# A change to a kernel

A Trainium2 kernel in Tile. Each change is traced through the code before it is run; then its result is given, and at the end why.

## The kernel

This version passes the check below. Parts that the changes do not touch are left out, as marked.

~~~python
from contextlib import ExitStack
import concourse.bass as bass
import concourse.tile as tile
from concourse import mybir
from concourse._compat import with_exitstack
from concourse.masks import make_identity
F32 = mybir.dt.float32
I32 = mybir.dt.int32
BF16 = mybir.dt.bfloat16
AF = mybir.ActivationFunctionType
OP = mybir.AluOpType
AX = mybir.AxisListType
PSUM = bass.MemoryType.PSUM
DRAM = bass.MemoryType.DRAM
P = 128
# ... lines 16 to 19 left out
def kernel_body(
    ctx: ExitStack,
    tc: tile.TileContext,
    x: bass.AP,
    src: bass.AP,
    dst: bass.AP,
    edge_type: bass.AP,
    node_type: bass.AP,
    Wk: bass.AP,
    bk: bass.AP,
    Wq: bass.AP,
    bq: bass.AP,
    Wv: bass.AP,
    bv: bass.AP,
    Wa: bass.AP,
    ba: bass.AP,
    rel_pri: bass.AP,
    rel_att: bass.AP,
    rel_msg: bass.AP,
    skip: bass.AP,
    ln_g: bass.AP,
    ln_b: bass.AP,
    gW: bass.AP,
    att_src: bass.AP,
    att_dst: bass.AP,
    g_bias: bass.AP,
    gamma: bass.AP,
    beta: bass.AP,
    out: bass.AP,
):
    nc = tc.nc
    N, D = x.shape
    E = src.shape[0]
    T = Wk.shape[0]
    R, H = rel_pri.shape
    DK = D // H
    FC = D // P
    BN = P - 2
    NB = -(-N // BN)
    LAST = N - (NB - 1) * BN
    NJ = 7
# ... lines 61 to 68 left out
    assert D == 256 and H == 4 and DK == 64 and R < 7 and N < 8191 - BN
    assert WHOLE + 1 == NJ and NB <= 50 and REST <= 14 * P and NT % G == 0 and TC <= P and SL * SC == EL
    pers = ctx.enter_context(tc.tile_pool(name="pers", bufs=1))
    dram = ctx.enter_context(tc.tile_pool(name="dram", bufs=1, space=DRAM))
    key_d = dram.tile([1, EL + 2], F32, name="key_d")
    dst_d = dram.tile([1, EL + 2], F32, name="dst_d")
    row_d = dram.tile([1, EL], BF16, name="row_d")
    prev_d = dram.tile([1, EL], F32, name="prev_d")
    next_d = dram.tile([1, EL], F32, name="next_d")
    wprev_d = dram.tile([1, NT], F32, name="wprev_d")
    wnext_d = dram.tile([1, NT], F32, name="wnext_d")
    prev0_d = dram.tile([1, EL], F32, name="prev0_d")
    next0_d = dram.tile([1, EL], F32, name="next0_d")
# ... lines 82 to 88 stand in the diff
    AV = D + 2
    def dap(t, offset, ap):
        a = t[:, :]
        return bass.AP(tensor=a.tensor, offset=a.offset + offset, ap=ap)
    def bcast(a, n, parts=P):
        return bass.AP(tensor=a.tensor, offset=a.offset, ap=[[0, parts], [1, n]])
    ident = pers.tile([P, P], F32, name="ident")
    make_identity(nc, ident)
    ones = pers.tile([P, P], F32, name="ones")
    nc.vector.memset(ones, 1.0)
    ipart_i = pers.tile([P, 1], I32, name="ipart_i")
    nc.gpsimd.iota(ipart_i, pattern=[[0, 1]], base=0, channel_multiplier=1)
    ipart = pers.tile([P, 1], F32, name="ipart")
    nc.vector.tensor_copy(ipart, ipart_i)
    ifree_i = pers.tile([P, P], I32, name="ifree_i")
    nc.gpsimd.iota(ifree_i, pattern=[[1, P]], base=0, channel_multiplier=0)
    ifree = pers.tile([P, P], F32, name="ifree")
    nc.vector.tensor_copy(ifree, ifree_i)
# ... lines 107 to 109 left out
    same = pers.tile([P, NT], F32, name="same")
    start = pers.tile([P, NT, 2], BF16, name="start")
    blk = pers.tile([1, NT], I32, name="blk")
    idx = pers.tile([P, NT, 2], I32, name="idx")
# ... lines 114 to 118 left out
    def norm_stats(pool, a, tag):
        st = pool.tile([P, nc.vector.BN_STATS_DIM], F32, name="st_" + tag)
        nc.vector.bn_stats(out=st, in_=a)
        mv = pool.tile([P, nc.vector.BN_AGGR_DIM], F32, name="mv_" + tag)
        nc.vector.bn_aggr(out=mv, in_=st)
        rs = pool.tile([P, 1], F32, name="rs_" + tag)
        nc.scalar.activation(rs, mv[:, 1:2], AF.Sqrt, bias=eps_t)
        nc.vector.reciprocal(rs, rs)
        return mv[:, 0:1], rs
    def rows_of(b):
        return LAST if b == NB - 1 else BN
    def load_rows(t, a, b):
        n = rows_of(b)
        nc.sync.dma_start(t[1 : n + 1], a[b * BN : b * BN + n, :])
    def store_rows(a, b, t, eng=None):
        n = rows_of(b)
        (eng or nc.sync).dma_start(a[b * BN : b * BN + n, :], t[1 : n + 1])
    def load_types(pool, b):
        t = pool.tile([P, P], I32, name="ntype")
        n = rows_of(b)
        nc.gpsimd.memset(t, -1)
        nc.sync.dma_start(
            t[:, 1 : n + 1], bass.AP(tensor=node_type.tensor, offset=node_type.offset + b * BN, ap=[[0, P], [1, n]])
        )
        oh = pool.tile([T, P], F32, name="ntype_oh")
        nc.vector.tensor_scalar(oh, t[:T], ipart[:T], None, op0=OP.is_equal)
        return t, oh
    def by_type(pool, psum, a, nt, tag):
        ps = psum.tile([P, FC, P], F32, name="nps")
        for c in range(FC):
            nc.tensor.transpose(ps[:, c, :], a[:, c * P : (c + 1) * P], ident)
        m = pool.tile([P, T, FC, P], F32, name=tag)
        for t in range(T):
            nc.vector.scalar_tensor_tensor(
                m[:, t], nt[:, None, :].to_broadcast([P, FC, P]), float(t), ps, op0=OP.is_equal, op1=OP.mult
            )
        return m
    def linear_rows(ps, m, W, oh, bias):
        for t in range(T):
            for c in range(FC):
                nc.tensor.matmul(ps, m[:, t, c, :], W[:, t, c, :], start=(t == 0 and c == 0), stop=False)
# ... lines 160 to 167 stand in the diff
    C = G
    NC = NT // C
    cont = l0c.tile([P, NC], F32, name="cont")
    target = l0c.tile([P, NC], F32, name="target")
    with ExitStack() as st:
        scores = st.enter_context(tc.tile_pool(name="scorep", bufs=1))
        sbig = st.enter_context(tc.tile_pool(name="sbig", bufs=1))
        swork = st.enter_context(tc.tile_pool(name="swork", bufs=2))
        nconst = st.enter_context(tc.tile_pool(name="nconst", bufs=1))
        nwork = st.enter_context(tc.tile_pool(name="nwork", bufs=2))
        ps_t = st.enter_context(tc.tile_pool(name="ps_t", bufs=1, space=PSUM))
        ps_n = st.enter_context(tc.tile_pool(name="ps_n", bufs=6, space=PSUM))
        W = NJ * P
        RR = 50
        full_rest = REST // P
        def load_edges(a, fill, name):
            t = sbig.tile([P, NJ, P], I32, name=name, tag=name)
            nc.gpsimd.memset(t[:, NJ - 1, :], fill)
            nc.sync.dma_start(
                t[:, :WHOLE, :].rearrange("q j p -> q (j p)"),
                bass.AP(tensor=a.tensor, offset=a.offset, ap=[[WHOLE * P, P], [1, WHOLE * P]]),
            )
            o = a.offset + WHOLE * P * P
            nc.sync.dma_start(
                t[RR : RR + full_rest, NJ - 1, :], bass.AP(tensor=a.tensor, offset=o, ap=[[P, full_rest], [1, P]])
            )
            n = REST - full_rest * P
            if n:
                nc.sync.dma_start(
                    t[RR + full_rest : RR + full_rest + 1, NJ - 1, :n],
                    bass.AP(tensor=a.tensor, offset=o + full_rest * P, ap=[[n, 1], [1, n]]),
                )
            return t
        NONE = 8191
        dst_s = load_edges(dst, NONE, "dst_s")
        typ_s = load_edges(edge_type, 7, "typ_s")
        src_s = load_edges(src, 0, "src_s")
        def load_w(pool, W, name):
            t = pool.tile([P, T, FC, D], F32, name=name)
            for i in range(T):
                nc.scalar.dma_start(t[:, i], W[i].rearrange("(c p) o -> p c o", p=P))
            return t
        def load_b(pool, b, name):
# ... lines 211 to 218 stand in the diff
            rows = slice((h % 2) * DK, (h % 2 + 1) * DK)
            nc.scalar.dma_start(ra_s[rows, h // 2], rel_att[:, h].rearrange("r d e -> d r e"))
            nc.scalar.dma_start(rm_s[rows, h // 2], rel_msg[:, h].rearrange("r d e -> d r e"))
        pri = nconst.tile([P, R, H], F32, name="pri")
        nc.scalar.dma_start(pri.rearrange("p r h -> p (r h)"), bcast(rel_pri, R * H))
        nc.vector.tensor_scalar(pri, pri, 1.0 / float(DK) ** 0.5, None, op0=OP.mult)
        for h in range(H):
            rows = slice((h % 2) * DK, (h % 2 + 1) * DK)
            nc.vector.tensor_tensor(
                ra_s[rows, h // 2], ra_s[rows, h // 2], pri[rows, :, h : h + 1].to_broadcast([DK, R, DK]), op=OP.mult
            )
        ntr_i = sbig.tile([NB, P], I32, name="ntr_i")
        nc.gpsimd.memset(ntr_i, -1)
        nc.sync.dma_start(
            ntr_i[: NB - 1, 1 : BN + 1],
            bass.AP(tensor=node_type.tensor, offset=node_type.offset, ap=[[BN, NB - 1], [1, BN]]),
        )
        nc.sync.dma_start(
            ntr_i[NB - 1 : NB, 1 : LAST + 1],
            bass.AP(tensor=node_type.tensor, offset=node_type.offset + (NB - 1) * BN, ap=[[LAST, 1], [1, LAST]]),
        )
        ntr = sbig.tile([NB, P], F32, name="ntr")
        nc.vector.tensor_copy(ntr, ntr_i)
        nt_c = ps_n.tile([P, NB], F32, name="nps")
        nc.tensor.transpose(nt_c, ntr, ident[:NB, :NB])
        sk = sbig.tile([P, T], F32, name="sk")
        nc.sync.dma_start(sk, bcast(skip, T))
        nc.scalar.activation(sk, sk, AF.Sigmoid)
        nc.vector.memset(alpha, 0.0)
        for t in range(T):
            one = swork.tile([P, NB], F32, name="one")
# ... lines 250 to 294 stand in the diff
            dst_f = sbig.tile([P, NJ, P], F32, name="dst_f", tag="dst_f")
            nc.vector.tensor_copy(dst_f, dst_s)
            past = sbig.tile([P, NB + 1], F32, name="past")
            flat = dst_f.rearrange("q j p -> q (j p)")
            for b in range(NB):
                if b % 2:
                    junk = sort_s[:, 0, :]
                    nc.vector.tensor_scalar(
                        junk, flat, float(b * BN), 0.0, op0=OP.is_ge, op1=OP.add, accum_out=past[:, b : b + 1]
                    )
                else:
                    junk = sort_s[:, 1, :]
                    edge = swork.tile([P, 1], F32, name="edge", bufs=4)
                    nc.gpsimd.memset(edge, 0.5 - b * BN)
                    nc.scalar.activation(junk, flat, AF.Sign, bias=edge, accum_out=past[:, b : b + 1])
            nc.vector.tensor_scalar(past[:, 0:NB:2], past[:, 0:NB:2], float(W), 0.5, op0=OP.add, op1=OP.mult)
            nc.vector.tensor_scalar(past[:, NB:], dst_f[:, NJ - 1, 0:1], 0.0, None, op0=OP.mult)
            num_ps = ps_n.tile([NB, 2], F32, name="nps")
            nc.tensor.matmul(num_ps[:, 0:1], past[:, 0:NB], ones[:, 0:1], start=True, stop=True)
            nc.tensor.matmul(num_ps[:, 1:2], past[:, 1:], ones[:, 0:1], start=True, stop=True)
            num = sbig.tile([NB, 2], F32, name="num")
            nc.vector.tensor_copy(num, num_ps)
            last = sbig.tile([NB, 1], F32, name="last")
            nc.vector.tensor_scalar(last, ipart[:NB], float(NB - 1), float(P * W - E), op0=OP.is_equal, op1=OP.mult)
            nc.vector.tensor_add(num[:, 1:2], num[:, 1:2], last)
            npad = sbig.tile([NB, 1], I32, name="npad")
            nc.vector.tensor_sub(npad, num[:, 0:1], num[:, 1:2])
            nc.vector.tensor_scalar(npad, npad, P - 1, None, op0=OP.bitwise_and)
            nc.vector.tensor_scalar(npad, npad, -1.0, float(P), op0=OP.mult, op1=OP.add)
            nc.vector.tensor_scalar(npad, npad, P - 1, None, op0=OP.bitwise_and)
            npad_f = sbig.tile([NB, 1], F32, name="npad_f")
            nc.vector.tensor_copy(npad_f, npad)
            fill = sbig.tile([NB, 1], F32, name="fill")
            nc.vector.tensor_scalar(fill, ipart[:NB], float(BN), float(BN - 1 - NONE), op0=OP.mult, op1=OP.add)
            inside = sbig.tile([NB, P], F32, name="inside")
            nc.vector.tensor_scalar(inside, ifree[:NB], npad_f, fill, op0=OP.is_lt, op1=OP.mult)
            nc.vector.tensor_scalar(dst_s[:NB, NJ - 1, :], inside, float(NONE), None, op0=OP.add)
            B = [sort_s[:, i, :].rearrange("q (j p) -> q j p", p=P) for i in range(2)]
            A = [sort_s[:, 2, :], sbig.tile([P, W], F32, name="cols1", tag="cols1")]
            word = B[0].bitcast(I32)
# ... lines 335 to 338 left out
            nc.vector.memset(A[1][:, NT:], 1.0)
            place = sbig.tile([P, P], I32, name="place")
            nc.gpsimd.iota(place, pattern=[[1, P]], base=0, channel_multiplier=P)
            gray = sbig.tile([P, P], I32, name="gray")
            nc.vector.tensor_scalar(gray, place, 1, None, op0=OP.logical_shift_right)
            nc.vector.tensor_tensor(gray, gray, place, op=OP.bitwise_xor)
            tile_no = sbig.tile([P, W], I32, name="tile_no", tag="tile_no")
            nc.gpsimd.iota(tile_no, pattern=[[1, W]], base=0, channel_multiplier=0)
            gray_t = sbig.tile([P, W], I32, name="gray_t", tag="gray_t")
            nc.vector.tensor_scalar(gray_t, tile_no, 1, None, op0=OP.logical_shift_right)
            nc.vector.tensor_tensor(gray_t, gray_t, tile_no, op=OP.bitwise_xor)
            def sign(a, bit, shape, name):
                m = swork.tile(shape, I32, name=name, bufs=1)
                nc.vector.tensor_scalar(m, a, bit, 31, op0=OP.logical_shift_right, op1=OP.logical_shift_left)
# ... lines 353 to 375 left out
            def turn(parts):
                ps = ps_t.tile([P, 8 * P], F32, name="turn")
                for j in range(NJ):
                    nc.tensor.transpose(ps[:, j * P : (j + 1) * P], parts(j), ident)
                return ps[:, :W]
            first = swork.tile([P, P], I32, name="sign_r", bufs=1)
            nc.vector.tensor_scalar(first, place, 2, None, op0=OP.bitwise_xor)
            nc.vector.tensor_scalar(first, first, 1, 31, op0=OP.logical_shift_right, op1=OP.logical_shift_left)
            nc.vector.tensor_tensor(word, word, first[:, None, :].to_broadcast([P, NJ, P]), op=OP.bitwise_xor)
            now = 0
            for k in range(1, 8):
                for bit in range(k - 1, -1, -1):
                    in_rows(B[1 - now], B[now], 1 << bit)
                    now = 1 - now
                if k < 7:
                    word = B[now].bitcast(I32)
                    m = sign(gray, k, [P, P], "sign_r")
                    nc.vector.tensor_tensor(word, word, m[:, None, :].to_broadcast([P, NJ, P]), op=OP.bitwise_xor)
                if k in (4, 6):
                    yield
            for k in range(8, 18):
                yield
                ps = turn(lambda j: B[now][:, j, :])
                if k == 17:
                    nc.vector.tensor_scalar(gray_t, tile_no, 512, None, op0=OP.bitwise_xor)
                m = sign(gray_t, k - 8, [P, W], "sign_c")
                nc.vector.tensor_tensor(A[0].bitcast(I32), ps.bitcast(I32), m, op=OP.bitwise_xor)
                now = 0
                for bit in range(k - 8, -1, -1):
                    in_cols(A[1 - now], A[now], 1 << bit)
                    now = 1 - now
                yield
                ps = turn(lambda j: A[now][:, j * P : (j + 1) * P])
                ps = ps.rearrange("q (j s p) -> q j s p", s=2, p=P // 2)
                high = B[1].rearrange("q j (s p) -> q j s p", s=2)[:, :, 1, :]
                nc.vector.tensor_copy(high, ps[:, :, 1, :])
                v = B[0].rearrange("q j (s p) -> q j s p", s=2)
                nc.vector.tensor_tensor(v[:, :, 0, :], ps[:, :, 0, :], high, op=OP.min)
                nc.vector.tensor_tensor(v[:, :, 1, :], ps[:, :, 0, :], high, op=OP.max)
                now = 0
                for bit in range(5, -1, -1):
                    in_rows(B[1 - now], B[now], 1 << bit)
                    now = 1 - now
            def block_of(a, name):
                o = sbig.tile(list(a.shape), I32, name=name, tag="block")
                nc.vector.tensor_scalar(o, a, 1, None, op0=OP.logical_shift_right)
                nc.vector.tensor_scalar(o, o, 4162.0, None, op0=OP.mult)
                nc.vector.tensor_scalar(o, o, 18, None, op0=OP.logical_shift_right)
                nc.vector.tensor_scalar(o, o, float(NB - 1), None, op0=OP.min)
                return o
            def node_in_block(o, d, b, r):
                nc.vector.scalar_tensor_tensor(o, b, -float(BN), d, op0=OP.mult, op1=OP.add)
                far = sbig.tile(list(o.shape), F32, name="far", tag="far")
                nc.vector.tensor_scalar(far, r, 7.0, 1000.0, op0=OP.is_equal, op1=OP.mult)
# ... lines 430 to 433 left out
            ps = turn(lambda j: B[now][:, j, :])
            wr = B[now].rearrange("q j p -> q (j p)").bitcast(I32)
            wc = A[0][:, :NT].bitcast(I32)
            nc.vector.tensor_copy(A[0], ps)
            def field(w, shift, mask, shape, name, tag):
                o = sbig.tile(shape, I32, name=name, tag=tag)
                nc.vector.tensor_scalar(o, w, shift, mask, op0=OP.logical_shift_right, op1=OP.bitwise_and)
                return o
            edge_t = sbig.tile([1, 1], F32, name="edge_t")
# ... lines 443 to 454 left out
            key_i = sbig.tile([P, W], I32, name="key_i", tag="dst_s")
            nc.vector.tensor_scalar(key_i, wr, 13, None, op0=OP.logical_shift_right)
            key_f = sbig.tile([P, W], F32, name="key_f", tag="typ_s")
            nc.vector.tensor_copy(key_f, key_i)
            store(key_d, 1, key_f)
            other = sbig.tile([P, W], F32, name="other", tag="src_s")
            nc.vector.memset(other, 0.0)
            dr = field(wr, 16, NONE, [P, W], "dr", "dst_f")
            drf = sbig.tile([P, W], F32, name="drf", tag="cols1")
            rr = field(wr, 13, 7, [P, W], "rr", "tile_no")
            dlr = sbig.tile([P, W], F32, name="dlr", tag="gray_t")
            far = node_in_block(dlr, dr, block_of(dr, "br"), rr)
            nc.vector.scalar_tensor_tensor(drf, far, 16.0, dr, op0=OP.mult, op1=OP.add)
            store(dst_d, 1, drf)
# ... lines 469 to 475 stand in the diff
                (dst_d, drf, 0, prev_d, wprev_d),
                (dst_d, drf, 2, next_d, wnext_d),
            )):
# ... lines 479 to 485 stand in the diff
                nc.vector.tensor_reduce(whole, other.rearrange("q (j p) -> q j p", p=P), AX.X, OP.min)
                nc.sync.dma_start(dap(wd, 0, [[1, P], [P, NJ - 1]]), whole[:, : NJ - 1])
                nc.sync.dma_start(dap(wd, (NJ - 1) * P, [[1, P // 2], [1, 1]]), whole[: P // 2, NJ - 1 :])
            dc = field(wc, 16, NONE, [P, NT], "dc", "dst_s")
            rc = field(wc, 13, 7, [P, NT], "rc", "tile_no")
            bc = block_of(dc, "bc")
            nc.vector.tensor_copy(blk, bc[0:1])
            nc.vector.memset(same[:, 0:1], 0.0)
            nc.vector.tensor_tensor(same[:, 1:], bc[:, 1:], bc[:, : NT - 1], op=OP.is_equal)
            keyc = sbig.tile([P, NT], F32, name="keyc", tag="src_s")
            nc.vector.scalar_tensor_tensor(keyc, dc, 8.0, rc, op0=OP.mult, op1=OP.add)
            dlf = sbig.tile([P, NT], F32, name="dlf", tag="gray_t")
            node_in_block(dlf, dc, bc, rc)
            nc.vector.tensor_copy(dl, dlf)
            ends_in = sbig.tile([P, 3, NC], F32, name="ends_in")
# ... lines 501 to 503 left out
            ends_ps = ps_n.tile([P, 3, NC], F32, name="nps")
            for i, p in enumerate((0, P - 1, P - 1)):
                nc.tensor.matmul(
                    ends_ps[:, i, :], ident[:, p : p + 1].to_broadcast([P, P]), ends_in[:, i, :], start=True, stop=True
                )
            ends = sbig.tile([P, 3, NC], F32, name="ends")
            nc.vector.tensor_copy(ends, ends_ps)
            nc.vector.memset(cont, 0.0)
            nc.vector.tensor_tensor(cont[:, 1:], ends[:, 0, 1:], ends[:, 1, : NC - 1], op=OP.is_equal)
            nc.vector.tensor_tensor(target, ends[:, 0, :], ends[:, 1, :], op=OP.is_equal)
            nc.vector.tensor_tensor(target, target, cont, op=OP.mult)
            nc.vector.memset(target[:, NC - 1 :], 0.0)
            nc.vector.tensor_scalar(target, target, -1.0, 1.0, op0=OP.mult, op1=OP.add)
            nc.vector.tensor_tensor(target[:, 1:], target[:, 1:], ends[:, 2, : NC - 1], op=OP.mult)
            of_chunk = keyc[:, : NT - C].rearrange("p (c t) -> p c t", t=C)
            nc.vector.tensor_tensor(
                of_chunk, of_chunk, ends[:, 1, : NC - 1, None].to_broadcast([P, NC - 1, C]), op=OP.not_equal
            )
            nc.vector.memset(keyc[:, NT - C :], 1.0)
            nc.vector.tensor_tensor(dl0, keyc, dlf, op=OP.mult)
            nc.vector.tensor_scalar(idx[:, :, 1], wc, NONE, None, op0=OP.bitwise_and)
# ... lines 525 to 540 stand in the diff
        o = a if dtype == BF16 else pool.tile([P, G, P], dtype, name="nbe_oh")
        nc.vector.tensor_scalar(o, a, ipart, None, op0=OP.is_equal)
        return o
    def gather(to, table, index):
        nc.gpsimd.indirect_dma_start(
            out=to, out_offset=None, in_=table[:, :], in_offset=bass.IndirectOffsetOnAxis(ap=index, axis=0)
        )
    with ExitStack() as st:
        GT = 4
        NL, L = 12, 6
        cst = st.enter_context(tc.tile_pool(name="a0k", bufs=1))
        cp = st.enter_context(tc.tile_pool(name="a0c", bufs=1))
# ... lines 553 to 557 left out
        ring = cst.tile([P, NL, L + 1, D], F32, name="ring")
# ... lines 559 to 561 left out
        def gather_more():
            while gathered[0] < NT:
# ... lines 564 to 566 left out
                gather(
                    ring[:, t % NL, slot(t) : slot(t) + 2, :].rearrange("p a d -> p (a d)"), kv_d, idx[:, t, 0:1]
                )
                gathered[0] += 1
        def ordered(ins, mine, others):
            tc.declare_no_dep(ins.ins, group=others, reason="the TensorE reads q before it makes the sums")
            tc.add_to_no_dep_group(mine, ins.ins)
        top_row = cst.tile([P, 1], F32, name="top_row")
        keep = cst.tile([P, 1], F32, name="keep")
        nc.vector.tensor_scalar(top_row, ipart, 0.0, None, op0=OP.is_equal)
# ... lines 577 to 579 left out
        whole = cst.tile([1, 2, H, C], F32, name="whole")
# ... lines 581 to 590 left out
        def chain(c, res):
            keeps = cp.tile([P, 2, P], F32, name="keeps", bufs=2)
            for i, (d, wd) in enumerate(((prev0_d, wprev0_d), (next0_d, wnext0_d))):
# ... lines 594 to 603 left out
            for k in range(0, C, 8):
                t0 = c * C + k
                oh = []
                for i in range(0, 8, GT):
# ... lines 608 to 611 left out
                    oh.append(op.tile([P, GT, P], F32, name="nbe"))
                    nc.vector.tensor_scalar(oh[-1], near, ipart, None, op0=OP.is_equal)
                _, bs = nc.values_load_multi_w_load_instructions(
                    blk[0:1, t0 : t0 + 8],
                    engines=[mybir.EngineType.PE],
                    min_val=0,
                    max_val=NB - 1,
                    skip_runtime_bounds_check_because="blk is at most NB - 1",
# ... lines 620 to 646 left out
            x = pt.tile([P, P], F32, name="turn")
# ... lines 648 to 652 left out
            def scans(a, flags, whole, run, op0, op1, init, late):
                rev = lambda v, back: v[:, ::-1] if back else v
                one = [cp.tile([P, P], F32, name="one%d" % i) for i in range(2)]
# ... lines 656 to 658 left out
                ps = pt.tile([1, 2, H, C], F32, name="turn")
# ... lines 660 to 676 left out
                cps = pt.tile([P, 2], F32, name="turn")
# ... lines 678 to 708 left out
                mps = pt.tile([1, H, C], F32, name="turn")
# ... lines 710 to 726 left out
                dps = pt.tile([1, H, C], F32, name="turn")
# ... lines 728 to 731 left out
            x = pt.tile([P, P], F32, name="turn")
# ... lines 733 to 741 left out
                fps = pt.tile([P, H], F32, name="turn")
# ... lines 743 to 756 left out
        def bulk(c, w, factor):
            wvs, sums = {}, {}
            hot = {}
            def weigh(j):
# ... lines 761 to 766 left out
                for h in range(H):
                    cols = slice(h * DK, (h + 1) * DK)
# ... lines 769 to 783 left out
            if c:
                t = c * C - 1
                _, (at,) = nc.values_load_multi_w_load_instructions(
                    blk[0:1, t : t + 1],
                    engines=[mybir.EngineType.PE, mybir.EngineType.DVE],
                    min_val=0,
                    max_val=NB - 1,
                    skip_runtime_bounds_check_because="blk is at most NB - 1",
                )
                move = wp.tile([P, P], F32, name="move", bufs=1)
                nc.vector.tensor_scalar(
                    move, ifree, target[:, c : c + 1], top_row, op0=OP.is_equal, op1=OP.mult
                )
                a = QA[:, bass.ds(at, 1), :].rearrange("p a d -> p (a d)")
# ... lines 798 to 801 left out
                nc.vector.tensor_tensor(
                    moved[:, :D].rearrange("p (h e) -> p h e", h=H),
                    ps[:, :D].rearrange("p (h e) -> p h e", h=H),
                    factor[:, :, None].to_broadcast([P, H, DK]),
                    op=OP.mult,
                )
                nc.scalar.copy(moved[:, D:], ps[:, D:])
# ... lines 809 to 812 left out
            for j in range(C):
                t = c * C + j
                if j % 8 == 0:
                    _, bs = nc.values_load_multi_w_load_instructions(
                        blk[0:1, t : t + 8],
                        engines=[mybir.EngineType.DVE],
                        min_val=0,
                        max_val=NB - 1,
                        skip_runtime_bounds_check_because="blk is at most NB - 1",
# ... lines 822 to 839 left out
        for _ in chain(0, res):
            pass
        for c in range(NC):
            todo = bulk(c, res["w"], res.get("factor"))
            ahead = chain(c + 1, res) if c + 1 < NC else iter(())
            for k in range(C // 2):
                next(ahead, None)
                if k in (1, 3) or k % 2 and k > 4:
                    next(todo, None)
            for _ in todo:
                next(ahead, None)
            for _ in ahead:
                pass
    acc0 = QA[:, :NB, :]
    adst = pers.tile([P, NB, 3, 2 * H], BF16, name="adst")
    nc.vector.tensor_scalar(has, acc0[:, :, D + 1], 0.0, None, op0=OP.is_gt)
    nc.vector.tensor_scalar(nhas, acc0[:, :, D + 1], 0.0, None, op0=OP.is_equal)
# ... lines 857 to 859 left out
    with ExitStack() as st:
        cst = st.enter_context(tc.tile_pool(name="e0c", bufs=1))
        wk = st.enter_context(tc.tile_pool(name="e0w", bufs=3))
        pp = st.enter_context(tc.tile_pool(name="e0p", bufs=8, space=PSUM))
        wa_s, ba_s = load_w(cst, Wa, "wa_s"), load_b(cst, ba, "ba_s")
        gb_s = cst.tile([T, 2, D], F32, name="gb_s")
        nc.scalar.dma_start(gb_s[:, 0, :], ln_g)
        nc.scalar.dma_start(gb_s[:, 1, :], ln_b)
        gw_s = cst.tile([P, FC, D], F32, name="gw_s")
        nc.scalar.dma_start(gw_s, gW.rearrange("(c p) o -> p c o", p=P))
        asd = cst.tile([P, 2, D], F32, name="asd")
        nc.scalar.dma_start(asd[:, 0, :], bcast(att_src, D))
        nc.scalar.dma_start(asd[:, 1, :], bcast(att_dst, D))
        a_sd = cst.tile([P, NB, 2, H], F32, name="a_sd")
        XB = 4
        xbuf = cst.tile([P, XB, D], F32, name="xbuf")
        hbuf = cst.tile([P, XB, D], F32, name="hbuf")
        nc.gpsimd.memset(xbuf, 0.0)
        nc.gpsimd.memset(hbuf, 0.0)
        def block(b):
            ag = wk.tile([P, D], F32, name="ag")
            xb = xbuf[:, b % XB, :]
# ... lines 882 to 888 stand in the diff
            tr = pp.tile([P, D], F32, name="nps")
            linear_rows(tr, m, wa_s, oh, ba_s)
            gb = pp.tile([P, 2, D], F32, name="nps")
            nc.tensor.matmul(gb, oh, gb_s, start=True, stop=True)
            o = wk.tile([P, D], F32, name="o")
            nc.vector.tensor_scalar(o, hb, nalpha[:, b : b + 1], None, op0=OP.mult)
            nc.vector.scalar_tensor_tensor(o, tr, alpha[:, b : b + 1], o, op0=OP.mult, op1=OP.add)
            mean, rs = norm_stats(wk, o, "o")
            nc.vector.tensor_scalar(o, o, mean, rs, op0=OP.subtract, op1=OP.mult)
            nc.vector.tensor_mul(o, o, gb[:, 0, :])
            nc.vector.tensor_add(o, o, gb[:, 1, :])
            hn = wk.tile([P, D], F32, name="hn")
            nc.scalar.activation(hn, hb, AF.Copy, scale=nhas[:, b : b + 1])
# ... lines 902 to 904 left out
            nc.vector.tensor_add(xn, xb, o)
            mean, rs = norm_stats(wk, xn, "x")
            h2 = wk.tile([P, D], F32, name="h2")
            nc.vector.tensor_scalar(h2, xn, mean, rs, op0=OP.subtract, op1=OP.mult)
            nc.scalar.activation(h2, h2, AF.Relu)
            nc.vector.tensor_add(xn, xn, h2)
            store_rows(r_d, b, xn)
            yield
            hp = pp.tile([P, FC, P], F32, name="nps")
            for c in range(FC):
                nc.tensor.transpose(hp[:, c, :], h2[:, c * P : (c + 1) * P], ident)
            hT = wk.tile([P, FC, P], F32, name="hT")
            nc.scalar.copy(hT, hp)
            wp = pp.tile([P, D], F32, name="nps")
            for c in range(FC):
                nc.tensor.matmul(wp, hT[:, c, :], gw_s[:, c, :], start=(c == 0), stop=(c == FC - 1))
            xw = wk.tile([P, H, XW], F32, name="xw")
            nc.scalar.copy(xw[:, :, :DK], wp.rearrange("p (h e) -> p h e", h=H))
# ... lines 923 to 929 left out
            store_rows(xw_d, b, xw.rearrange("p h e -> p (h e)"))
        parts = []
        for b in range(NB + 3):
            if b < NB:
                parts.append(block(b))
# ... lines 935 to 941 left out
        for i in range(3):
            nc.vector.tensor_copy(adst[:, :, i, :], es)
            if i < 2:
                nc.vector.tensor_tensor(es, es, adst[:, :, i, :], op=OP.subtract)
# ... lines 946 to 951 left out
    with ExitStack() as st:
        GT = 4
        GC = C // GT
        DEEP = 2 * GC + 3
        cst = st.enter_context(tc.tile_pool(name="b1k", bufs=1))
        cp = st.enter_context(tc.tile_pool(name="b1c", bufs=1))
        op = st.enter_context(tc.tile_pool(name="b1o", bufs=2))
        rp = st.enter_context(tc.tile_pool(name="b1r", bufs=DEEP))
# ... lines 960 to 964 left out
        for i, (p, sign) in enumerate(((0, -1.0), (P - 1, 1.0))):
            at = cst.tile([P, 1], F32, name="at%d" % i)
            nc.vector.tensor_scalar(at, ipart, float(p), sign, op0=OP.is_equal, op1=OP.mult)
            nc.vector.tensor_scalar(sel[:, i, :], ones, at, None, op0=OP.mult)
# ... lines 969 to 971 left out
        fp = pt.tile([P, 2, NC], F32, name="turn")
# ... lines 973 to 980 left out
        run = cst.tile([1, 2, H, C], F32, name="run")
        whole = cst.tile([1, 2, H, C], F32, name="whole")
# ... lines 983 to 990 left out
            g = groups[i] = rp.tile([P, GT, H, XW], F32, name="rows")
# ... lines 992 to 1019 left out
        def destination_scores(c):
            ps = pa.tile([P, 2, 512], F32, name="ad")
            half = ps[:, :, : C // 2 * 6 * H].rearrange("p a (t w) -> p a t w", w=6 * H)
            for k, near in enumerate(fetched[c][1]):
                nc.vector.tensor_scalar(near, near, ipart, None, op0=OP.is_equal)
                yield
                for j in range(C // 2):
                    t = c * C + k * C // 2 + j
                    if j % 8 == 0:
                        _, bs = nc.values_load_multi_w_load_instructions(
                            blk[0:1, t : t + 8],
                            engines=[mybir.EngineType.PE],
                            min_val=0,
                            max_val=NB - 1,
                            skip_runtime_bounds_check_because="blk is at most NB - 1",
# ... lines 1035 to 1051 left out
        def chain(c):
# ... lines 1053 to 1062 left out
            x = pt.tile([P, P], F32, name="turn")
# ... lines 1064 to 1068 left out
            one = [cp.tile([P, P], F32, name="one%d" % i) for i in range(2)]
# ... lines 1070 to 1074 left out
            ps = pt.tile([1, 2, H, C], F32, name="turn")
# ... lines 1076 to 1091 left out
            cps = pt.tile([P, 2], F32, name="turn")
# ... lines 1093 to 1108 left out
            x = pt.tile([P, P], F32, name="turn")
# ... lines 1110 to 1119 left out
                ps = pt.tile([P, H], F32, name="turn")
# ... lines 1121 to 1138 left out
        def prepare(i, part):
# ... lines 1140 to 1142 left out
            ex, ends, _ = res[c]
            rows = groups[i]
            mine = slice(g * GT, (g + 1) * GT)
# ... lines 1146 to 1149 left out
            wv, oh = ready[i]
# ... lines 1151 to 1174 left out
        def multiply(t):
            if t % 8 == 0:
                _, bs = nc.values_load_multi_w_load_instructions(
                    blk[0:1, t : t + 8],
                    engines=[mybir.EngineType.DVE],
                    min_val=0,
                    max_val=NB - 1,
                    skip_runtime_bounds_check_because="blk is at most NB - 1",
# ... lines 1183 to 1185 left out
            wv, oh = ready[t // GT]
# ... lines 1187 to 1198 left out
        with tc.manual_schedule():
# ... lines 1200 to 1218 left out
            for c in range(NC):
                ahead = chain(c + 1) if c + 1 < NC else iter(())
# ... lines 1221 to 1243 left out
    with ExitStack() as st:
        cst = st.enter_context(tc.tile_pool(name="e1c", bufs=1))
        wk = st.enter_context(tc.tile_pool(name="e1w", bufs=3))
# ... lines 1247 to 1252 left out
        XB = 4
        xbuf = cst.tile([P, XB, H * XW], F32, name="xbuf")
# ... lines 1255 to 1261 left out
        xbuf = xbuf.rearrange("p x (h e) -> p x h e", h=H)
# ... lines 1263 to 1283 left out
        nc.scalar.activation(mu, sum_ps, AF.Copy, scale=1.0 / N)
# ... lines 1285 to 1294 left out
        nc.scalar.activation(sc, var_ps, AF.Sqrt, bias=eps_t, scale=1.0 / N)
# ... lines 1296 to 1323 left out
def kernel(**inputs):
# ... lines 1325 to 1331 left out
    for name in _INS:
        a = _np.ascontiguousarray(inputs[name])
        arrays[f"in_{name}_dram"] = a
        args.append(nc.dram_tensor(f"in_{name}_dram", a.shape, _mybir.dt.from_np(a.dtype), kind="ExternalInput").ap())
    for i, (shape, dtype) in enumerate(_OUTS):
        dt = _mybir.dt.from_np(_np.dtype(dtype))
        args.append(nc.dram_tensor(f"out_{i}_dram", shape, dt, kind="ExternalOutput").ap())
# ... lines 1339 to 1343 left out
~~~

## The check

Each version is built for the chip and then run in the instruction-level simulator with its race detector on. The run must end, and the outputs must be finite and agree with the reference within bounds. A version can fail by a data race, a semaphore race, a deadlock, NaN or inf, wrong values, a read of memory that it has not written, or a refusal by the build. The simulator fills memory that was never written with NaN and refuses most reads of bytes that still belong to an earlier tile. Tile gives a tile its slot at its first write; tiles of one tag take their slots in the order in which the code first writes them, while other ready work may be reordered; a deadlock over slots is found when the kernel is built.

## Change 1, to the kernel above

~~~diff
--- before.py
+++ after.py
@@ -82,7 +82,9 @@
     wprev0_d = dram.tile([1, NT], F32, name="wprev0_d")
     wnext0_d = dram.tile([1, NT], F32, name="wnext0_d")
     kv_d = dram.tile([N * R, 2 * D], F32, name="kv_d")
-    h_d = dram.tile([N, D], F32, name="h_d")
+    SB = (N + T * (P - 1)) // P
+    sorted_d = dram.tile([SB * P, D + 1], F32, name="sorted_d")
+    hq_d = dram.tile([N, 2 * D], F32, name="hq_d")
     r_d = dram.tile([N, D], F32, name="r_d")
     XW = DK + 1
     xw_d = dram.tile([N, H * XW], F32, name="xw_d")
@@ -160,8 +162,7 @@
         nc.tensor.matmul(ps, oh, bias, start=False, stop=True)
     qapool = tc.tile_pool(name="qapool", bufs=1)
     QA = qapool.__enter__().tile([P, NB + 1, AV], F32, name="QA")
-    nc.vector.memset(QA[:, 0, :D], 0.0)
-    nc.vector.memset(QA[:, :, D:], 0.0)
+    nc.gpsimd.memset(QA, 0.0)
     l0p = tc.tile_pool(name="l0p", bufs=1)
     l0c = l0p.__enter__()
     dl0 = l0c.tile([P, NT], BF16, name="dl0")
@@ -211,8 +212,12 @@
             t = pool.tile([T, D], F32, name=name)
             nc.scalar.dma_start(t, b)
             return t
-        wq_s, wk_s, wv_s = load_w(nconst, Wq, "wq_s"), load_w(nconst, Wk, "wk_s"), load_w(nconst, Wv, "wv_s")
-        bk_s, bq_s, bv_s = load_b(nconst, bk, "bk_s"), load_b(nconst, bq, "bq_s"), load_b(nconst, bv, "bv_s")
+        w_s = nconst.tile([P, FC, T, 3, D], F32, name="w_s")
+        b_s = nconst.tile([T, 3, D], F32, name="b_s")
+        for i, (w, b) in enumerate(((Wq, bq), (Wk, bk), (Wv, bv))):
+            for t in range(T):
+                nc.scalar.dma_start(w_s[:, :, t, i, :], w[t].rearrange("(c p) o -> p c o", p=P))
+            nc.scalar.dma_start(b_s[:, i, :], b)
         ra_s = nconst.tile([P, FC, R, DK], F32, name="ra_s")
         rm_s = nconst.tile([P, FC, R, DK], F32, name="rm_s")
         for h in range(H):
@@ -250,45 +255,173 @@
             nc.vector.tensor_scalar(one, nt_c, float(t), None, op0=OP.is_equal)
             nc.vector.scalar_tensor_tensor(alpha, one, sk[:, t : t + 1], alpha, op0=OP.mult, op1=OP.add)
         nc.vector.tensor_scalar(nalpha, alpha, -1.0, 1.0, op0=OP.mult, op1=OP.add)
-        XB = 3
-        xbuf = nconst.tile([P, XB, D], F32, name="xbuf")
-        nc.gpsimd.memset(xbuf, 0.0)
+        NX = -(-N // P)
+        REM = N - (NX - 1) * P
+        typ_i = sbig.tile([NX, P], I32, name="typ_i")
+        nc.gpsimd.memset(typ_i, -1)
+        nc.scalar.dma_start(
+            typ_i[: NX - 1], bass.AP(tensor=node_type.tensor, offset=node_type.offset, ap=[[P, NX - 1], [1, P]])
+        )
+        nc.scalar.dma_start(
+            typ_i[NX - 1 : NX, :REM],
+            bass.AP(tensor=node_type.tensor, offset=node_type.offset + (NX - 1) * P, ap=[[REM, 1], [1, REM]]),
+        )
+        typ_f = sbig.tile([NX, P], F32, name="typ_f")
+        nc.vector.tensor_copy(typ_f, typ_i)
+        typ_ps = ps_n.tile([P, NX], F32, name="nps")
+        nc.tensor.transpose(typ_ps, typ_f, ident[:NX, :NX])
+        of_type = sbig.tile([P, T, NX], F32, name="of_type")
+        for t in range(T):
+            nc.vector.tensor_scalar(of_type[:, t, :], typ_ps, float(t), None, op0=OP.is_equal)
+        upper = sbig.tile([P, P], F32, name="upper")
+        nc.vector.tensor_scalar(upper, ifree, ipart, None, op0=OP.is_ge)
+        many = ps_n.tile([P, 2, T * NX], F32, name="nps")
+        flat_types = of_type.rearrange("p t x -> p (t x)")
+        nc.tensor.matmul(many[:, 0, :], upper, flat_types, start=True, stop=True)
+        nc.tensor.matmul(many[:, 1, :], ones, flat_types, start=True, stop=True)
+        column = sbig.tile([P, T, NX], F32, name="column")
+        nc.vector.tensor_copy(column.rearrange("p t x -> p (t x)"), many[:, 1, :])
+        upto = sbig.tile([P, T, NX], F32, name="upto")
+        for t in range(T):
+            nc.vector.tensor_tensor_scan(upto[:, t, :], ones[:, :NX], column[:, t, :], 0.0, OP.mult, OP.add)
+        count = sbig.tile([P, T], F32, name="count")
+        nc.vector.tensor_copy(count, upto[:, :, NX - 1])
+        nc.vector.tensor_sub(upto, upto, column)
+        nc.vector.tensor_add(upto.rearrange("p t x -> p (t x)"), upto.rearrange("p t x -> p (t x)"), many[:, 0, :])
+        blocks_i = sbig.tile([P, T], I32, name="blocks_i")
+        nc.vector.tensor_copy(blocks_i, count)
+        nc.vector.tensor_scalar(blocks_i, blocks_i, float(P - 1), None, op0=OP.add)
+        nc.vector.tensor_scalar(blocks_i, blocks_i, 7, None, op0=OP.logical_shift_right)
+        stop_at = sbig.tile([P, T], F32, name="stop_at")
+        nc.vector.tensor_copy(stop_at, blocks_i)
+        begin = sbig.tile([P, T], F32, name="begin")
+        nc.vector.memset(begin[:, 0:1], 0.0)
+        for t in range(1, T):
+            nc.vector.tensor_add(stop_at[:, t : t + 1], stop_at[:, t - 1 : t], stop_at[:, t : t + 1])
+        nc.vector.tensor_scalar(begin[:, 1:], stop_at[:, : T - 1], float(P), None, op0=OP.mult)
+        kind_f = sbig.tile([T, SB], F32, name="kind_f")
+        nc.vector.tensor_scalar(kind_f, ifree[:T, :SB], stop_at[:T, 0:1], None, op0=OP.is_ge)
+        for t in range(1, T - 1):
+            nc.vector.scalar_tensor_tensor(
+                kind_f, ifree[:T, :SB], stop_at[:T, t : t + 1], kind_f, op0=OP.is_ge, op1=OP.add
+            )
+        kind_i = sbig.tile([1, SB], I32, name="kind_i")
+        nc.vector.tensor_copy(kind_i, kind_f[0:1])
+        kind_oh = sbig.tile([T, SB], F32, name="kind_oh")
+        nc.vector.tensor_scalar(kind_oh, kind_f, ipart[:T], None, op0=OP.is_equal)
+        place_f = sbig.tile([P, NX], F32, name="place_f")
+        for t in range(T):
+            nc.vector.tensor_scalar(upto[:, t, :], upto[:, t, :], begin[:, t : t + 1], -1.0, op0=OP.add, op1=OP.add)
+        nc.vector.tensor_mul(upto, upto, of_type)
+        nc.vector.tensor_add(place_f, upto[:, 0, :], upto[:, 1, :])
+        for t in range(2, T):
+            nc.vector.tensor_add(place_f, place_f, upto[:, t, :])
+        place_i = sbig.tile([P, NX], I32, name="place_i")
+        nc.vector.tensor_copy(place_i, place_f)
+        edge = sbig.tile([P, T], F32, name="edge")
+        nc.vector.tensor_add(edge, begin, count)
+        fills = sbig.tile([P, T], F32, name="fills")
+        nc.vector.tensor_scalar(fills, stop_at, float(P), ipart, op0=OP.mult, op1=OP.subtract)
+        nc.vector.tensor_scalar(fills, fills, -1.0, None, op0=OP.add)
+        spare = sbig.tile([P, T], F32, name="spare")
+        nc.vector.tensor_scalar(spare, ifree[:, SB : SB + T], float(P), ipart, op0=OP.mult, op1=OP.add)
+        good = sbig.tile([P, T], F32, name="good")
+        nc.vector.tensor_tensor(good, fills, edge, op=OP.is_ge)
+        nc.vector.tensor_sub(fills, fills, spare)
+        nc.vector.tensor_mul(fills, fills, good)
+        nc.vector.tensor_add(fills, fills, spare)
+        fills_i = sbig.tile([P, T], I32, name="fills_i")
+        nc.vector.tensor_copy(fills_i, fills)
+        def scatter(table, to, index, key):
+            i = nc.gpsimd.indirect_dma_start(
+                out=table,
+                out_offset=bass.IndirectOffsetOnAxis(ap=index, axis=0),
+                in_=to,
+                in_offset=None,
+                bounds_check=table.shape[0] - 1,
+                oob_is_err=False,
+            )
+            tc.declare_no_dep(i.ins, group=key, reason="each row is written once")
+            tc.add_to_no_dep_group(key, i.ins)
+        no_row = sbig.tile([P, D + 1], F32, name="no_row")
+        nc.gpsimd.memset(no_row, 0.0)
+        nc.vector.tensor_scalar(no_row[:, D:], ipart, float(N), None, op0=OP.add)
+        for b in range(N // P + 1, SB):
+            nc.sync.dma_start(sorted_d[b * P : (b + 1) * P, :], no_row)
+        number = sbig.tile([P, NX], I32, name="number")
+        nc.gpsimd.iota(number, pattern=[[P, NX]], base=0, channel_multiplier=1)
+        for t in range(T):
+            scatter(sorted_d[:, :], no_row, fills_i[:, t : t + 1], "sorted")
+        for j in range(NX):
+            n = P if j < NX - 1 else REM
+            xr = swork.tile([P, D + 1], F32, name="xr", bufs=5)
+            nc.scalar.dma_start(xr[:n, :D], x[j * P : j * P + n, :])
+            nc.scalar.copy(xr[:, D:], number[:, j : j + 1])
+            scatter(sorted_d[:, :], xr[:n, :], place_i[:n, j : j + 1], "sorted")
+        node_no = sbig.tile([P, SB], I32, name="node_no")
+        kinds = {}
         def node_inputs(b):
-            xb = xbuf[:, b % XB, :]
-            load_rows(xb, x, b)
-            nt, oh = load_types(nwork, b)
-            mean, rs = norm_stats(nwork, xb, "n")
-            hb = nwork.tile([P, D], F32, name="hb")
-            nc.vector.tensor_scalar(hb, xb, mean, rs, op0=OP.subtract, op1=OP.mult)
+            xb = nwork.tile([P, D + 1], F32, name="xb")
+            nc.sync.dma_start(xb, sorted_d[b * P : (b + 1) * P, :])
+            nc.scalar.copy(node_no[:, b : b + 1], xb[:, D:])
+            mean, rs = norm_stats(nwork, xb[:, :D], "n")
+            hq = nwork.tile([P, 2, D], F32, name="hq")
+            hb = hq[:, 0, :]
+            nc.vector.tensor_scalar(hb, xb[:, :D], mean, rs, op0=OP.subtract, op1=OP.mult)
             nc.scalar.activation(hb, hb, AF.Relu)
-            store_rows(h_d, b, hb)
-            return by_type(nwork, ps_n, hb, nt, "hm"), oh
-        def node_block(b, m, oh):
-            qp = ps_n.tile([P, D], F32, name="nps")
-            linear_rows(qp, m, wq_s, oh, bq_s)
-            nc.scalar.copy(QA[:, b + 1, :D], qp)
-            n = rows_of(b)
+            ps = ps_n.tile([P, FC, P], F32, name="nps")
+            for c in range(FC):
+                nc.tensor.transpose(ps[:, c, :], hb[:, c * P : (c + 1) * P], ident)
+            hT = nwork.tile([P, FC, P], F32, name="hT")
+            nc.scalar.copy(hT, ps)
+            return hq, hT
+        def node_block(b, hq, hT):
+            if b % 8 == 0:
+                n = min(8, SB - b)
+                _, ks = nc.values_load_multi_w_load_instructions(
+                    kind_i[0:1, b : b + n],
+                    engines=[mybir.EngineType.PE],
+                    min_val=0,
+                    max_val=T - 1,
+                    skip_runtime_bounds_check_because="a block is of one of T types",
+                )
+                kinds.update({b + i: k for i, k in enumerate(ks)})
+            kind = bass.ds(kinds.pop(b), 1)
+            qk = ps_n.tile([P, 2, D], F32, name="nps")
+            v = ps_n.tile([P, D], F32, name="nps")
+            for o, cols in ((qk.rearrange("p i d -> p (i d)"), slice(0, 2)), (v, slice(2, 3))):
+                for c in range(FC):
+                    nc.tensor.matmul(
+                        o, hT[:, c, :], w_s[:, c, kind, cols, :].rearrange("p a i d -> p (a i d)"),
+                        start=(c == 0), stop=False,
+                    )
+                nc.tensor.matmul(
+                    o, kind_oh[:, b : b + 1].to_broadcast([T, P]), b_s[:, cols, :].rearrange("p i d -> p (i d)"),
+                    start=False, stop=True,
+                )
+            nc.scalar.copy(hq[:, 1, :], qk[:, 0, :])
+            scatter(hq_d[:, :], hq.rearrange("p i d -> p (i d)"), node_no[:, b : b + 1], "hq")
+            kv = nwork.tile([P, 2, D], F32, name="kv", bufs=1)
+            nc.scalar.copy(kv[:, 0, :], qk[:, 1, :])
+            nc.vector.tensor_copy(kv[:, 1, :], v)
+            tp = ps_n.tile([P, 2, FC, P], F32, name="nps")
+            for i in range(2):
+                for c in range(FC):
+                    nc.tensor.transpose(tp[:, i, c, :], kv[:, i, c * P : (c + 1) * P], ident)
+            ts = nwork.tile([P, 2, FC, P], F32, name="kvT", bufs=1)
+            nc.scalar.copy(ts, tp)
             rel = nwork.tile([P, R, 2, H, DK], F32, name="rel")
-            for i, (W, bias, A, name) in enumerate(((wk_s, bk_s, ra_s, "k"), (wv_s, bv_s, rm_s, "v"))):
-                tp = ps_n.tile([P, FC, P], F32, name="nps")
-                for o in range(FC):
-                    cols = slice(o * P, (o + 1) * P)
-                    for t in range(T):
-                        for c in range(FC):
-                            nc.tensor.matmul(
-                                tp[:, o, :], W[:, t, c, cols], m[:, t, c, :], start=(t == 0 and c == 0), stop=False
-                            )
-                    nc.tensor.matmul(tp[:, o, :], bias[:, cols], oh, start=False, stop=True)
-                ts = nwork.tile([P, FC, P], F32, name=name + "T")
-                nc.scalar.copy(ts, tp)
+            for i, A in enumerate((ra_s, rm_s)):
                 for h in range(H):
                     rows = slice((h % 2) * DK, (h % 2 + 1) * DK)
                     rp = ps_n.tile([P, R, DK], F32, name="nps")
-                    nc.tensor.matmul(rp, ts[rows, h // 2, :], A[rows, h // 2], start=True, stop=True)
+                    nc.tensor.matmul(rp, ts[rows, i, h // 2, :], A[rows, h // 2], start=True, stop=True)
                     nc.scalar.copy(rel[:, :, i, h, :], rp)
-            nc.sync.dma_start(
-                kv_d[b * BN * R : (b * BN + n) * R, :].rearrange("(n r) d -> n (r d)", r=R),
-                rel[1 : n + 1].rearrange("p r i h e -> p (r i h e)"),
+            scatter(
+                kv_d.rearrange("(n r) d -> n (r d)", r=R),
+                rel.rearrange("p r i h e -> p (r i h e)"),
+                node_no[:, b : b + 1],
+                "kv",
             )
         def sort_edges():
             sort_s = scores.tile([P, 3, W], F32, name="sort_s", tag="scores")
@@ -469,7 +602,7 @@
             dlh = sbig.tile([P, W], BF16, name="dlh")
             nc.vector.tensor_copy(dlh, dlr)
             store(row_d, 0, dlh)
-            begins = sbig.tile([P, 2, W], F32, name="begins")
+            begins = [B[1 - now].rearrange("q j p -> q (j p)"), sbig.tile([P, W], F32, name="begins")]
             for i, (ids, mine, o, d, wd) in enumerate((
                 (key_d, key_f, 0, prev0_d, wprev0_d),
                 (key_d, key_f, 2, next0_d, wnext0_d),
@@ -479,7 +612,7 @@
                 load(other, ids, o)
                 nc.vector.tensor_tensor(other, mine, other, op=OP.is_equal)
                 if o == 0:
-                    nc.vector.tensor_scalar(begins[:, i // 2, :], other, -1.0, 1.0, op0=OP.mult, op1=OP.add)
+                    nc.vector.tensor_scalar(begins[i // 2], other, -1.0, 1.0, op0=OP.mult, op1=OP.add)
                 nc.vector.tensor_scalar(other, other, 1.0, BIG, op0=OP.subtract, op1=OP.mult)
                 store(d, 0, other)
                 whole = sbig.tile([P, NJ], F32, name="whole%d" % i)
@@ -525,16 +658,23 @@
             nc.vector.scalar_tensor_tensor(idx[:, :, 0], idx[:, :, 1], float(R), rc, op0=OP.mult, op1=OP.add)
             for i in range(2):
                 yield
-                ps = turn(lambda j: begins[:, i, j * P : (j + 1) * P])
+                ps = turn(lambda j: begins[i][:, j * P : (j + 1) * P])
                 nc.vector.tensor_copy(start[:, :, i], ps[:, :NT])
         sort = sort_edges()
         ahead = node_inputs(0)
-        for b in range(NB):
+        for b in range(SB):
             next(sort, None)
-            mine, ahead = ahead, node_inputs(b + 1) if b + 1 < NB else None
+            mine, ahead = ahead, node_inputs(b + 1) if b + 1 < SB else None
             node_block(b, *mine)
         for _ in sort:
             pass
+        QG = 7
+        for b in range(0, NB - 1, QG):
+            nc.sync.dma_start(
+                QA[1 : BN + 1, b + 1 : b + QG + 1, :D],
+                hq_d[b * BN : (b + QG) * BN, D:].rearrange("(b p) d -> p b d", p=BN),
+            )
+        nc.sync.dma_start(QA[1 : LAST + 1, NB, :D], hq_d[(NB - 1) * BN : N, D:])
     def node_by_edge(pool, c, dtype=F32):
         a = pool.tile([P, G, P], BF16, name="nbe")
         nc.sync.dma_start(a.rearrange("p g e -> p (g e)"), dap(row_d, c * G * P, [[0, P], [1, G * P]]))
@@ -882,7 +1022,7 @@
             load_rows(xb, x, b)
             nt, oh = load_types(wk, b)
             hb = hbuf[:, b % XB, :]
-            load_rows(hb, h_d, b)
+            load_rows(hb, hq_d[:, :D], b)
             nc.vector.tensor_scalar(ag, acc0[:, b, :D], rnrel[:, b : b + 1], None, op0=OP.mult)
             m = by_type(wk, pp, ag, nt, "tm")
             yield
~~~

### Trace

1. The hunks, in order.
- DRAM: `h_d` gives way to `sorted_d` [SB·128, 257] and `hq_d` [N, 512].
- `QA`: one GpSimd memset of the whole tile.
- Weights merge into `w_s` [128, 2, T, 3, 256] and `b_s`.
- New type sort: `typ_i`, `of_type`, `many` (tag `nps`), `place_i`, `fills_i`, `no_row`, `xr` (5 slots), scatters in group "sorted".
- `node_inputs` and `node_block`: read `sorted_d`, PSUM tiles `ps`, `qk`, `v`, `tp`, `rp`, scatters "hq" and "kv".
- `begins[0]` aliases `B[1 - now]`.
- The loop runs SB trips; `QA` is loaded from `hq_d` by sevens.
- `load_rows(hb, hq_d[:, :D], b)`.

2. Sizes. N, T and R are not printed. W = 896 and the stores of `whole` cover 6·128 + 64 = 832 tile entries; `RR = 50` and `NB <= 50` suggest NB = 50, so N lies in 6175..6300, NX is 49 or 50. `rp` [P, R, 64] fits one bank for R < 7. `place_f` needs T ≥ 2.

3. The `QA` load. `range(0, NB - 1, 7)` with NB = 50 gives b = 0, 7, ..., 42. The last trip writes slots 43..49 from rows 42·126 to 49·126 = 6174, and the final DMA writes slot 50 from row 6174. That tiles exactly. The constant 7 fits NB = 50, where NB − 1 is a multiple of 7. Partitions 0 and 127 keep the memset's zero, where the old code held finite q values. The readers of those rows are left out.

4. PSUM sizes. `many` is 2·T·NX·4 bytes: T = 4, NX = 50 gives 1600, one bank; T ≤ 5 fits. Its two matmuls each carry `start=True, stop=True`; the second clears bits, not data, and nothing accumulates afterwards. `qk` is 512 fp32, `tp` is 2·2·128 = 512 fp32: one bank each. `qk` and `v` are separate tiles, and the `qk` group ends before the `v` group begins. Slots: `ps` is freed by the copy to `hT`, `qk` and `v` by copies issued before `tp`; at most a few of 6 are needed at once. No cycle forms.

5. Operands. Each VectorE instruction on `typ_ps` or `many` has one PSUM input and an SBUF output. The moving operand `w_s[:, c, kind, 0:2, :]` is 512 contiguous columns, the limit. The register offset sits on the moving side. `kind_oh[:, b:b+1].to_broadcast([T, P])` is stationary, on T partitions; `b_s` is on T partitions too. `ts[rows, ...]` and `A[rows, ...]` start at the same partition, 0 or 64, and each `rp` is its own tile. `nc.scalar.copy` converts int32 to fp32 and back on integers below 8191; both dtypes are 4-byte and the values exact in fp32. `ifree[:, SB:SB+T]` ends near 57, inside 128.

6. `place_f`. `many[:, 0]` is upperᵀ·types with `upper[p, f] = f >= p`, an inclusive count down the partitions. Added to the exclusive column count, `begin`, and −1, it gives a unique row. Types of −1 give place 0, but only `place_i[:n]` is used on the last trip. `xr[:, D:]` is written on all partitions and `xr[:n, :]` is read, every byte written.

7. `fills`. Row = stop_at·128 − p − 1, kept where it is ≥ `edge` = begin + count. A type with count 1550 has 13 blocks, 114 padding rows, p = 0..113. The others get `spare` = (SB + t)·128 + p, above `bounds_check`, and are skipped. Real and padding rows are disjoint, so the "sorted" group names each row once.

8. Are all SB blocks written before `node_inputs` reads them? Used blocks number at least ⌈N/128⌉. The plain DMAs cover N//128 + 1 .. SB − 1. For N not a multiple of 128, ⌈N/128⌉ = N//128 + 1, so every block is covered. If N were 6272 with all counts multiples of 128, block 49 would be bare; that is improbable.

9. Those plain DMAs overlap rows that the scatters write, when the used blocks exceed N//128 + 1. Is the order kept? `tc.declare_no_dep(i.ins, group=key)` comes before `add_to_no_dep_group`, and only scatters join the group. The plain DMAs are not members, so each scatter onto `sorted_d[:, :]` keeps its write-after-write wait on them. The reader `dma_start(xb, sorted_d[...])` is not a member either, and must wait for all the scatters. How the builder tracks several group writers is not printed; the code declares nothing that would drop this edge.

10. Padding rows. They are zeros with number N + p. Variance 0 with `bias=eps_t` gives a finite `rs`, and `hb` is 0. Their index N + p exceeds N − 1 in both `hq_d` and the [N, R·512] view of `kv_d`, so they are skipped. Unused blocks get `kind_f` = T − 1 at most, since the sum has T − 1 terms: inside `max_val`. Real nodes appear once, so "hq" and "kv" name each row once and cover all N rows.

11. Scope of `declare_no_dep`. Within a group, the SBUF sides are only read by the scatters, so nothing but the DRAM write edges is dropped. Slot reuse of `xr`, `hq`, `rel` waits for the tile's release. `node_no[:, b]` is written by ScalarE before both scatters read it. `hq` has 2 slots: blocks b and b+1 are live, and b+2 waits for the scatter of b, whose inputs were all issued earlier. The later `gather` from `kv_d` is outside the group.

12. `begins[0]`. After the last loop, six swaps leave `now` = 0; `wr` views `B[0]`, `wc` views `A[0]` = `sort_s[:, 2]`, so `B[1]` is dead. It is written at i = 0 and read by `turn` after a `yield`; `sort_s` is one tile, tracked throughout. `B` is fp32, so the transpose dtype matches. Lines 443 to 454 are left out. `begins[1]` is written at i = 2. The late-binding `i` in the lambda is used at once inside `turn`.

13. Names. The new outer `edge` is shadowed by the local `edge` in `sort_edges`, and lives in another pool. `b` and `w` in the weight loop shadow nothing used later. `load_w` and `load_b` remain defined for the epilogue. `hq_d[:, :D]` sliced again by rows gives `hb`, written as `hq[:, 0, :]`.

14. SBUF. Added: `hq` 2 × 2048, `hT` 2 × 1024, `kv` 2048, `kvT` 2048, `xb` 2056, `xr` 5140, and about 6 KiB of small tiles: about 23 KiB. Removed: `hm` 2 × T × 1024 (8192 for T = 4), `kT` and `vT` 4096, `hb` 2048, `xbuf` 3072, `ntype` tiles 2048, half of `begins` 3584: about 23 KiB. The net is near zero; the total cannot be formed from the printed lines.

15. Weighing. No printed line shows a certain fault. The open points are the tight SBUF total, the builder's handling of register-offset matmuls and of the register loads, and the unprinted sizes. The riskiest new access is the scatter into `sorted_d` over rows also filled by plain DMAs; it is closed by `tc.add_to_no_dep_group(key, i.ins)` admitting only scatters, and by `good` keeping padding rows apart from real ones. The version is expected to pass.

Verdict before the run: it passes the check (chance of passing: 62 in 100).

### Result

The version passed the check. It also gave the right result on a Trainium2 chip.

## Why change 1 passed

A near version failed with a data race:

~~~text
RaceCondition: Single-core race (core 0)
WRITE(sorted_d_72) without proper synchronization with prior op WRITE(sorted_d_72) that updates DMASW4_49 to 16, but this WRITE only waited on DMASW4_49 >= 0. Both are SDMA packets (numbered per (queue, engine) ring, over the whole run, in the order their producers registered them): prior is packet #4 on SWDGE queue 0 (qPoolDynamic) engine 11; current is packet #5 on SWDGE queue 0 (qPoolDynamic) engine 11: same ring (engine 11), but no packet from #4 up to (not including) #5 carries DMB or WB, and a bit on the later packet itself orders nothing before it. Remedy: DMB or WB on the earlier packe [cut]
[cut]
~~~

From that version to this one:

~~~diff
--- before.py
+++ after.py
@@ -82,8 +82,8 @@
     wprev0_d = dram.tile([1, NT], F32, name="wprev0_d")
     wnext0_d = dram.tile([1, NT], F32, name="wnext0_d")
-    kv_d = dram.tile([(N + P) * R, 2 * D], F32, name="kv_d")
+    kv_d = dram.tile([N * R, 2 * D], F32, name="kv_d")
     SB = (N + T * (P - 1)) // P
-    sorted_d = dram.tile([(SB + 1) * P, D + 1], F32, name="sorted_d")
-    hq_d = dram.tile([N + P, 2 * D], F32, name="hq_d")
+    sorted_d = dram.tile([SB * P, D + 1], F32, name="sorted_d")
+    hq_d = dram.tile([N, 2 * D], F32, name="hq_d")
     r_d = dram.tile([N, D], F32, name="r_d")
     XW = DK + 1
@@ -324,16 +324,21 @@
         nc.vector.tensor_scalar(fills, stop_at, float(P), ipart, op0=OP.mult, op1=OP.subtract)
         nc.vector.tensor_scalar(fills, fills, -1.0, None, op0=OP.add)
-        spare = sbig.tile([P, 1], F32, name="spare")
-        nc.vector.tensor_scalar(spare, ipart, float(SB * P), None, op0=OP.add)
+        spare = sbig.tile([P, T], F32, name="spare")
+        nc.vector.tensor_scalar(spare, ifree[:, SB : SB + T], float(P), ipart, op0=OP.mult, op1=OP.add)
         good = sbig.tile([P, T], F32, name="good")
         nc.vector.tensor_tensor(good, fills, edge, op=OP.is_ge)
-        nc.vector.tensor_scalar(fills, fills, spare, None, op0=OP.subtract)
+        nc.vector.tensor_sub(fills, fills, spare)
         nc.vector.tensor_mul(fills, fills, good)
-        nc.vector.tensor_scalar(fills, fills, spare, None, op0=OP.add)
+        nc.vector.tensor_add(fills, fills, spare)
         fills_i = sbig.tile([P, T], I32, name="fills_i")
         nc.vector.tensor_copy(fills_i, fills)
         def scatter(table, to, index, key):
             i = nc.gpsimd.indirect_dma_start(
-                out=table, out_offset=bass.IndirectOffsetOnAxis(ap=index, axis=0), in_=to, in_offset=None
+                out=table,
+                out_offset=bass.IndirectOffsetOnAxis(ap=index, axis=0),
+                in_=to,
+                in_offset=None,
+                bounds_check=table.shape[0] - 1,
+                oob_is_err=False,
             )
             tc.declare_no_dep(i.ins, group=key, reason="each row is written once")
~~~

The weak place is the three scatter groups. `tc.declare_no_dep(i.ins, group=key, reason="each row is written once")` drops the write ordering among a group's scatters, so the code must make that promise true. The Trainium skill, "DMA: Bandwidth & Descriptors", states that even on one engine and queue an earlier DMA's write is not ordered before a later DMA's read or write; the message agrees for two writes.

The near version broke the promise. Its `spare` was `ipart + SB * P`, one column for all types, and `sorted_d` had `(SB + 1) * P` rows. The T scatters `scatter(sorted_d[:, :], no_row, fills_i[:, t : t + 1], "sorted")` therefore sent partition p to row SB·128 + p for every type where `good` is 0. A type has at most 127 padding rows, so partition 127 collides whenever T ≥ 2. The message names two writes of `sorted_d_72` with no wait, both on `qPoolDynamic`. Only the scatters write `sorted_d` from there, and real rows are unique, so the pair is two of these scatters.

Here `sorted_d` has `SB * P` rows, every `spare` value is at least SB·128, and `bounds_check=table.shape[0] - 1` with `oob_is_err=False` drops those rows. The same check drops padding numbers N + p from `hq_d` and `kv_d`, which the near version kept in range in several blocks (a likely second race; no message shows it). The chip run gave the right result.

The trace in hindsight. Steps 7 and 10 decided it: spare rows lie "above `bounds_check`, and are skipped", so each group writes a row once. Step 3's contrast is empty: with type -1 the old `m` and `oh` were zero in columns 0 and 127, so the old q at partitions 0 and 127 was zero too. Step 15 ranked the plain `no_row` DMAs first and did not name `bounds_check`, the line the near version lacked. Steps 2, 3, 4 and 14 rested on guessed N, T and NB; step 9 on unprinted tracking of group writers; step 12 on left-out lines. The pass settles, for these inputs, the SBUF total, the register-offset matmuls, the seven-block `QA` load and block coverage in step 8.

To carry over. When scatters share a `declare_no_dep` group on the promise that each row is written once, list the index of every lane, the dummy and padding lanes included, across all scatters of the group. Dummy lanes in such a group must be sliced off, dropped by `bounds_check`, or land on rows that no other lane of the group names.
